# A change to a kernel

A Trainium2 kernel in raw Bass for eight cores. Each change is traced through the code before it is run; then its result is given, and at the end why.

## The inputs

From the reference program:

~~~python
kernel_name = 'mk_conv_preact_d4_conv_nhwc256_r4_4f69e1'
~~~

The reference program's inputs, by name, type and shape, before any split over the cores:

~~~text
x: float32 [2, 64, 64, 64]
L0_conv_kernel: float32 [3, 3, 2, 32, 64]
L0_conv_bias: float32 [64]
L1_conv_W: float32 [64, 64]
L2_conv_W: float32 [64, 64]
L3_conv_W_in: float32 [256, 64]
L3_conv_conv_w: float32 [128, 1, 4]
L3_conv_conv_b: float32 [128]
L3_conv_W_out: float32 [64, 128]
~~~

## The kernel

This version passes the check below. Parts that the changes do not touch are left out, as marked.

~~~python
from contextlib import ExitStack
import concourse.bass as bass
from concourse import mybir
F32 = mybir.dt.float32
F16 = mybir.dt.float16
U32 = mybir.dt.uint32
ALU = mybir.AluOpType
ACT = mybir.ActivationFunctionType
CORES = 8
B, IMG, C = 2, 64, 64
SHARES = CORES // B
T = IMG * IMG
HALVES = 2
HC = HALVES * C
HT = T // HALVES
HROWS = IMG // HALVES
QT = T // SHARES
SEAMS = SHARES
CTX = C // 2
LAYERS = 2
BANK = 512
CHUNKS = HT // BANK
TILES = T // 128
HTILES = HT // 128
DI = 128
TAPS = 4
GN_EPS = 1e-5
SIM_EPS = 1e-12
XN_SCALE = 256.0
P_SCALE = 2.0 ** 14
RELU_SCALE = P_SCALE ** 0.5 / XN_SCALE ** 2
T_SCALE = 16.0
EXPONENT = 0x7F800000
STEP_TILES = 4
GROUPS = T // BANK
PCOLS = STEP_TILES * BANK
COLUMNS = 2
QUAD = 32
QUADS = 128 // QUAD
LATER_GROUPS = {2: (6, 7, 4, 5), 4: (7, 6), 6: ()}
def blocks_in_order():
    order = []
    for g in range(0, GROUPS, COLUMNS):
        own = range(g, g + COLUMNS)
        inner = [(a, q) for a in own for q in own if q <= a]
        if g:
            inner.sort(key=lambda block: block[0] == block[1])
            order += inner + [(a, q) for a in LATER_GROUPS[g] for q in own]
        else:
            order += [(a, q) for q in own for a in range(q, CHUNKS)]
            order += [(a, q) for a in range(CHUNKS, GROUPS) for q in own]
    return order
BLOCKS = blocks_in_order()
STEPS = len(BLOCKS)
QUARTERED = [step for step, (a, g) in enumerate(BLOCKS) if a == g and COLUMNS <= g < GROUPS - COLUMNS]
TURNED = [step for step, (a, g) in enumerate(BLOCKS) if a != g or step in QUARTERED]
HALF_BANK = BANK // 2
HALF_TILES = STEP_TILES // 2
QUARTER = HALF_TILES * HALF_BANK
QUARTERED_COLS = PCOLS - QUARTER
AHEAD, MORE_AHEAD = 2, 3
TURN_LAG = 2
R_SLOTS, P_SLOTS, Q_SLOTS, TURN_SLOTS = 3, 4, 3, 4
PAIRS = (0, 2)
PARTIALS = [(0, a) for a in range(COLUMNS, GROUPS)] + [(2, 6), (2, 7), (4, 7)]
Y_BANKS = (4, 5, 4, 5, 6, 7, 4, 5)
Z_BANKS = (6, 7, 6, 7, 6, 7, 6, 7, 5)
def is_turned(step):
    return step in TURNED
def columns_of(step, tile):
    return HALF_BANK if step in QUARTERED and tile < HALF_TILES else BANK
def tiles_of(weights, step, e):
    if step not in QUARTERED:
        return weights[:, e * 2 * BANK:(e + 1) * 2 * BANK].rearrange("p (z c n) -> p z c n", z=HALF_TILES, c=2)
    if e == 0:
        return weights[:, 0:QUARTER].rearrange("p (z c n) -> p z c n", z=HALF_TILES, c=1)
    return weights[:, QUARTER:QUARTERED_COLS].rearrange("p (c z n) -> p z c n", z=HALF_TILES, c=2)
def made_cols(step):
    return slice(0, QUARTERED_COLS if step in QUARTERED else PCOLS)
def turned_before(step):
    return sum(k < step for k in TURNED)
def similar_until(step):
    return min(step + AHEAD + (step >= MORE_AHEAD), STEPS - 1) + 1
def squared_by_dve(step):
    return step == 0
def steps_done(kind, layer, step, others=False):
    return sum((kind(i) != others) * (layer + (i <= step)) for i in range(STEPS))
def partial_of(step):
    a, g = BLOCKS[step]
    first = g - g % COLUMNS
    return PARTIALS.index((first, a)) if (first, a) in PARTIALS else None
def sum_order():
    order = []
    for step in range(STEPS + TURN_LAG):
        if is_turned(step - TURN_LAG):
            a, g = BLOCKS[step - TURN_LAG]
            n = partial_of(step - TURN_LAG)
            order.append(("turned", step - TURN_LAG, ("y", a) if n is None else ("z", n)))
        if step < STEPS:
            order.append(("direct", step, ("y", BLOCKS[step][1])))
    return order
SUMS = sum_order()
FIRST_SUM = {to: (kind, step) for kind, step, to in reversed(SUMS)}
LAST_SUM = {to: (kind, step) for kind, step, to in SUMS}
EMPTIED = [[] for _ in range(STEPS)]
for kind, step, to in SUMS:
    if LAST_SUM[to] == (kind, step):
        EMPTIED[min(step + (TURN_LAG if kind == "turned" else 0) + 1, STEPS - 1)].append(to)
def group_of(to):
    return PARTIALS[to[1]][1] if to[0] == "z" else to[1]
LAST_TO = ("y", GROUPS - 1)
LAST_BANKS = (Y_BANKS[GROUPS - 1], PAIRS[0])
LAST_ADDED = {group_of(to): to for added in EMPTIED for to in added}
def bank_of(to):
    return (Z_BANKS if to[0] == "z" else Y_BANKS)[to[1]]
def bank_user_before(to):
    earlier = [other for other in FIRST_SUM if bank_of(other) == bank_of(to) and
               SUMS.index((*FIRST_SUM[other], other)) < SUMS.index((*FIRST_SUM[to], to))]
    return max(earlier, key=lambda other: SUMS.index((*FIRST_SUM[other], other)), default=None)
FIRST_KEYS = {a: step for step, (a, g) in reversed(list(enumerate(BLOCKS)))}
FIRST_QUERIES = {g: step for step, (a, g) in reversed(list(enumerate(BLOCKS)))}
NORMED = (3, 2, 0, 1)
VALUES_ORDER = (3, 2, 0, 1)
SQUARED_BY_ACT = (slice(0, BANK), slice(BANK, 2 * BANK), slice(2 * BANK, 2 * BANK + BANK // 2))
SQUARED_BY_DVE = (slice(3 * BANK, HT), slice(2 * BANK + BANK // 2, 3 * BANK))
LOW_AHEAD_OF_POOL = 2
SPREAD_BANKS = (4, 5)
VBATCH = 4
VALUE_BATCHES = HTILES // VBATCH
ROWS = BANK // IMG
LEAD = TAPS
STRIP_ROWS = HROWS + 2
TAP_ROWS = {0: 0, 2: CTX, 1: 2 * CTX}
CENTRE_ROW = 3 * CTX
NORM_PACK = 4
LAST_ROW = (HTILES // NORM_PACK - 1) * HALVES
CONST_WIDTHS = (128, HC, 128, LAST_ROW + 32, SEAMS)
START_WARM = 13
STRIPS_SHARED = 2
PLACED_WIDTHS = (3 * C, LAYERS * HC, 1)
WARM_PRODUCTS = ((0, 8), (10, 3), (6, 8), (10, 12))
OWN = 4
PIECE = QT // OWN
def half_of(h):
    return slice(h * C, (h + 1) * C)
def chunk(n):
    return slice(n * BANK, (n + 1) * BANK)
SHARED_COLS = [chunk(n) for n in range(CHUNKS - 1)] + [
    slice(HT - BANK, HT - BANK // 2), slice(HT - BANK // 2, HT)]
WITHIN_HALVES = (slice(0, BANK // 2), slice(BANK // 2, BANK))
SPARE_BANK = 5
def conv_bank(n, within):
    return SPARE_BANK if n == CHUNKS - 1 and within.start >= BANK // 2 else n
def own_piece(n):
    return slice(n * PIECE, (n + 1) * PIECE)
def strip_part(n):
    return 0 if n == 0 else n * ROWS + 2, (n + 1) * ROWS + 2
STRIP_INNER = slice(1, IMG - 1)
STRIP_EDGES = (
# ... lines 160 to 163 left out
class Chain:
    def __init__(self, eng, sem):
        self.eng, self.sem, self.n = eng, sem, 0
    def link(self, ins):
        self.n += 1
        ins.then_inc(self.sem, 1)
        self.eng.wait_ge(self.sem, self.n)
def build(nc, x, x_strips, constants, placed_weights, w_in, dw_w, dw_b, w_out, out):
    with ExitStack() as ctx:
        def sb(name, shape, dt=F32):
            return ctx.enter_context(nc.sbuf_tensor(name, shape, dt))
        def sem(name):
            return ctx.enter_context(nc.semaphore(name))
        X = sb("X", [HC, HT])
        Xn = sb("Xn", [HC, HT])
        Hn, Hsq = sb("Hn", [HC, HT]), sb("Hsq", [HC, HT])
        XS = sb("XS", [128, T], F16)
        XR = sb("XR", [128, T], F16)
        consts = sb("consts", [128, sum(CONST_WIDTHS)])
        starts = [sum(CONST_WIDTHS[:i]) for i in range(len(CONST_WIDTHS))]
        ident, quad_mean, strip_mean, tile_rows, mask = (
            consts[:, a:a + n] for a, n in zip(starts, CONST_WIDTHS))
        ones = sb("ones", [128, 128])
        placed = sb("placed", [128, sum(PLACED_WIDTHS)])
# ... lines 188 to 226 left out
        TW = sb("TW", [128, HALVES, HTILES, C])
        Rr = [sb(f"R{i}", [128, PCOLS])[:] for i in range(R_SLOTS)]
        Pp = [sb(f"P{i}", [128, PCOLS])[:] for i in range(P_SLOTS)]
        Pq = [sb(f"Pq{i}", [128, PCOLS])[:] for i in range(Q_SLOTS)]
        turned_P = sb("turned_P", [128, TURN_SLOTS, PCOLS])
        Pt = [turned_P[:, i, :] for i in range(TURN_SLOTS)]
        strips = turned_P[:].rearrange("p s n -> p (s n)")[:, 0:HALVES * STRIP_ROWS * IMG].rearrange(
            "p (h r w) -> p h r w", h=HALVES, w=IMG)
        strip = [strips[:, h] for h in range(HALVES)]
        seq = sb("seq", [2 * C, LEAD + QT])
        before = sb("before", [HC, TAPS - 1])
        Hs = sb("Hs", [2 * C, QT], F16)
        Su = [Xn[:, own_piece(n)] for n in range(OWN)]
        Sz = [Xn[:, own_piece(OWN + n)] for n in range(OWN)]
        Yg = [Hsq[:, own_piece(n)] for n in range(OWN)]
        PS = ctx.enter_context(nc.psum_tensor("PS", [128, 8, BANK], F32))
        def value_sums(v):
            return PS[:, v, :].rearrange("p (k h d) -> p h k d", h=HALVES, d=C)
        consts_loaded, placed_loaded, ssm_w_loaded = (
            sem(n) for n in ("consts_loaded", "placed_loaded", "ssm_w_loaded"))
        x_loaded = [sem(f"x_loaded{n}") for n in range(CHUNKS)]
        strip_loaded = [sem(f"strip_loaded{n}") for n in range(CHUNKS)]
        row_of_zeroed, rows_of_ready = sem("row_of_zeroed"), sem("rows_of_ready")
        ones_ready, eps_ready, seam_w_ready = sem("ones_ready"), sem("eps_ready"), sem("seam_w_ready")
        dve_step = sem("dve_step")
        wsq_ready, wnorm_ready, wstd_in, wstd_ready, wscaled_ready = (
            sem(n) for n in ("wsq_ready", "wnorm_ready", "wstd_in", "wstd_ready", "wscaled_ready"))
        wgate_ready, gate_lo_ready = sem("wgate_ready"), sem("gate_lo_ready")
        wtaps_ready, wtapsT_ready, w_last_ready = sem("wtaps_ready"), sem("wtapsT_ready"), sem("w_last_ready")
        stats_ready, gmean_ready, dev2_ready, gvar_ready, std_ready, norm_ready = (
            sem(n) for n in ("stats_ready", "gmean_ready", "dev2_ready", "gvar_ready", "std_ready", "norm_ready"))
        strip_dve_ready, strip_act_ready, conv_ready, x_updated = (
            sem(n) for n in ("strip_dve_ready", "strip_act_ready", "conv_ready", "x_updated"))
        h_ready, hsq_ready, hsq_dve_ready, n2_ready, n2max_ready, nrm_ready, inv_ready = (
            sem(n) for n in ("h_ready", "hsq_ready", "hsq_dve_ready", "n2_ready", "n2max_ready", "nrm_ready", "inv_ready"))
        bc_ready, xn_ready = sem("bc_ready"), sem("xn_ready")
        hi_ready = [sem(f"hi{h}_ready") for h in range(HALVES)]
        lo_ready = [sem(f"lo{h}_ready") for h in range(HALVES)]
        first_hi_crossed, first_lo_crossed = sem("first_hi_crossed"), sem("first_lo_crossed")
        keys_moved = [sem(f"keys{i}_moved") for i in range(CHUNKS)]
        queries_moved = [None] + [sem(f"queries{i}_moved") for i in range(1, GROUPS)]
        t_ready, tw_ready = sem("t_ready"), sem("tw_ready")
        s_ready, relu_done, sq_done, whole_ready, quads_turned, pv_done, turned_used, x_added, y_used, z_used = (
            sem(n) for n in ("s_ready", "relu_done", "sq_done", "whole_ready", "quads_turned", "pv_done", "turned_used",
                             "x_added", "y_used", "z_used"))
        last_half_summed = sem("last_half_summed")
        turned = [sem(f"turned{i}") for i in range(TURN_SLOTS)]
        def wait_squared(eng, layer, step):
            if squared_by_dve(step):
                eng.wait_ge(whole_ready, steps_done(squared_by_dve, layer, step))
            else:
                eng.wait_ge(sq_done, steps_done(squared_by_dve, layer, step, others=True))
        def nth_turned(layer, step):
            return layer * len(TURNED) + turned_before(step)
        def wait_turned(eng, n):
            eng.wait_ge(turned[n % TURN_SLOTS], 16 * QUADS * (n // TURN_SLOTS + 1))
        def wait_weights_used(eng, layer, step):
            if is_turned(step):
                eng.wait_ge(quads_turned, nth_turned(layer, step) + 1)
            eng.wait_ge(pv_done, layer * STEPS + step + 1)
        def wait_summed(eng, layer, to):
            kind, step = LAST_SUM[to]
            if kind == "turned":
                eng.wait_ge(turned_used, nth_turned(layer, step) + 1)
            else:
                eng.wait_ge(pv_done, layer * STEPS + step + 1)
        before_normed, before_ready, seq_first_ready, seq_second_ready, h_hi_ready, h_lo_ready = (
            sem(n) for n in ("before_normed", "before_ready", "seq_first_ready", "seq_second_ready", "h_hi_ready",
                             "h_lo_ready"))
        uz_ready, silu_done, gated_ready, o_ready, x_final, stored = (
            sem(n) for n in ("uz_ready", "silu_done", "gated_ready", "o_ready", "x_final", "stored"))
        block = ctx.enter_context(nc.Block())
        @block.sync
        def _(sp):
            for n in range(CHUNKS):
                sp.dma_start(X[:, chunk(n)], x[n]).then_inc(x_loaded[n], 16)
            sp.dma_start(consts[:], constants).then_inc(consts_loaded, 16)
            for n in range(CHUNKS):
                first, end = strip_part(n)
                sp.dma_start(strips[:, :, first:end, :], x_strips[:, :, first:end, :]).then_inc(strip_loaded[n], 16)
                if n == 0:
                    sp.dma_start(placed[:], placed_weights).then_inc(placed_loaded, 16)
            sp.dma_start(w_in_nat[:], w_in.rearrange("(s d) c -> d s c", s=2)).then_inc(ssm_w_loaded, 16)
            sp.dma_start(dw[:], dw_w.rearrange("d o k -> d (o k)")).then_inc(ssm_w_loaded, 16)
            sp.dma_start(dw_bias[:], dw_b.rearrange("(d o) -> d o", o=1)).then_inc(ssm_w_loaded, 16)
            sp.dma_start(w_out_nat[:], w_out).then_inc(ssm_w_loaded, 16)
            for layer in range(LAYERS):
                for i in range(1, CHUNKS):
                    own = chunk(i)
                    sp.wait_ge(lo_ready[0], layer * CHUNKS + i + 1)
                    sp.dma_start(XR[C:HC, own], XS[0:C, own]).then_inc(queries_moved[i], 16)
                    sp.dma_start(XR[0:C, own], XS[C:HC, own]).then_inc(queries_moved[i], 16)
                for i in range(CHUNKS):
                    cols = chunk(CHUNKS + i)
                    sp.wait_ge(hi_ready[1], layer * CHUNKS + i + 1)
                    sp.dma_start(XS[0:C, cols], XR[C:HC, cols]).then_inc(keys_moved[i], 16)
                    sp.wait_ge(lo_ready[1], layer * CHUNKS + i + 1)
                    sp.dma_start(XR[0:C, cols], XS[C:HC, cols]).then_inc(queries_moved[CHUNKS + i], 16)
                for step in TURNED:
                    n = nth_turned(layer, step)
                    slot = n % TURN_SLOTS
                    if n >= TURN_SLOTS:
                        sp.wait_ge(turned_used, n - TURN_SLOTS + 1)
                    sp.wait_ge(quads_turned, n + 1)
                    run = QUARTER // QUADS if step in QUARTERED else BANK
                    for q in range(QUADS):
                        sp.dma_start(Pt[slot][:, q * run:(q + 1) * run],
                                     Pq[n % Q_SLOTS][q * QUAD:(q + 1) * QUAD, 0:QUADS * run].rearrange(
                                         "r (b n) -> r b n", b=QUADS)).then_inc(turned[slot], 16)
            for n in range(OWN):
                sp.wait_ge(x_final, n + 1)
# ... lines 338 to 340 left out
        def _(pool):
# ... lines 342 to 344 left out
            for a in range(HTILES // NORM_PACK):
                view = row_of[:, a * NORM_PACK:(a + 1) * NORM_PACK, :].rearrange("r k (h c) -> r k h c", h=HALVES)
                nc.gpsimd.affine_select(out=view, in_=view, compare_op=ALU.not_equal, fill=1.0, base=-a * HALVES,
                                        pattern=[[-32, NORM_PACK], [-1, HALVES], [0, C]],
                                        channel_multiplier=1).then_inc(rows_of_ready, 1)
            pool.wait_ge(consts_loaded, 16)
            pool.wait_ge(placed_loaded, 16)
            for side, ky in enumerate((0, 2)):
                for k in range(SEAMS):
                    nc.gpsimd.tensor_tensor(conv_seam[:, side, k, :], conv_w[:, ky, :],
                                            mask[:, k:k + 1].to_broadcast([128, C]), ALU.mult).then_inc(seam_w_ready, 1)
            nc.gpsimd.tensor_tensor(w_sq[:], w_diag, w_diag, ALU.mult).then_inc(wsq_ready, 1)
            rows = half_of(1)
            for layer in range(LAYERS):
                pool.wait_ge(lo_ready[0], layer * CHUNKS + LOW_AHEAD_OF_POOL)
                for i in range(CHUNKS):
                    cols, at = chunk(i), chunk(CHUNKS + i)
                    pool.wait_ge(xn_ready, layer * CHUNKS + i + 1)
                    one = ones[rows, 0:1].to_broadcast([C, BANK])
                    nc.gpsimd.tensor_tensor(XR[rows, at], Xn[rows, cols], one, ALU.mult).then_inc(hi_ready[1], 1)
                    pool.wait_ge(hi_ready[1], layer * CHUNKS + i + 1)
                    nc.gpsimd.tensor_tensor(XS[rows, at], Xn[rows, cols], XR[rows, at], ALU.subtract).then_inc(
                        lo_ready[1], 1)
            other = half_of(1)
            pool.wait_ge(norm_ready, LAYERS + 2)
            nc.gpsimd.tensor_scalar(before[other, :], X[other, HT - (TAPS - 1):HT], gmean[other, 0:1], rstd[other, 0:1],
# ... lines 371 to 377 left out
        def _(act):
            def group_std(done):
                act.wait_ge(gmean_ready, done)
                nc.scalar.activation(dev2[:], PS[:, 6, 0:1], ACT.Square, bias=mv[:, 0:1], scale=-1.0).then_inc(dev2_ready, 1)
                act.wait_ge(gvar_ready, done)
                nc.scalar.activation(gstd[:], PS[:, 4, 0:1], ACT.Sqrt, bias=eps[:]).then_inc(std_ready, 1)
# ... lines 384 to 387 left out
            for n in range(CHUNKS):
                act.wait_ge(strip_loaded[n], 16)
                first, end = strip_part(n)
                for h in range(1 if n < STRIPS_SHARED else 0, HALVES):
                    part = strip[h][:, first:end, STRIP_INNER]
                    ins = nc.scalar.activation(part, part, ACT.Identity, bias=nshift[:], scale=rstd[:])
# ... lines 394 to 396 left out
            for layer in range(LAYERS):
                if layer == 1:
                    act.wait_ge(wtapsT_ready, 1)
                    nc.scalar.activation(w_taps[:].rearrange("p s d -> p (s d)"), PS[:, 3, 0:2 * DI], ACT.Copy)
                    nc.scalar.activation(gate_t[:], PS[0:C, 3, 2 * DI:3 * DI], ACT.Copy)
                    for half in (half_of(0), half_of(1)):
                        nc.scalar.activation(gate_hi[half, :], PS[0:C, 3, 2 * DI:3 * DI], ACT.Copy)
                    nc.scalar.activation(w_outT[:], PS[:, 3, 3 * DI:3 * DI + C], ACT.Copy).then_inc(w_last_ready, 1)
                group_std(layer + 2)
                act.wait_ge(norm_ready, layer + 2)
                for cols in SQUARED_BY_ACT:
                    nc.scalar.activation(Hsq[:, cols], X[:, cols], ACT.Square, bias=nshift[:],
                                         scale=rstd[:]).then_inc(hsq_ready, 1)
                for n, v in enumerate(VALUES_ORDER):
                    if n == 1:
                        act.wait_ge(n2max_ready, layer + 1)
                        nc.scalar.activation(nrm[:], n2[:], ACT.Sqrt).then_inc(nrm_ready, 1)
                    act.wait_ge(t_ready, layer * VALUE_BATCHES + n + 1)
                    nc.scalar.activation(TW[:, :, v * VBATCH:(v + 1) * VBATCH, :], value_sums(v), ACT.Copy).then_inc(
                        tw_ready, 1)
                def high_part(i):
                    act.wait_ge(xn_ready, layer * CHUNKS + i + 1)
                    cols = chunk(i)
                    nc.scalar.activation(XS[0:C, cols], Xn[0:C, cols], ACT.Copy).then_inc(hi_ready[0], 1)
                    if i == 0:
                        nc.scalar.activation(XR[C:HC, cols], Xn[0:C, cols], ACT.Copy).then_inc(first_hi_crossed, 1)
                def relu(step, parts=range(2)):
                    at = layer * STEPS + step
                    if at >= R_SLOTS:
                        wait_squared(act, *divmod(at - R_SLOTS, STEPS))
                    for e in parts:
                        bank = PAIRS[(at * 2 + e) % len(PAIRS)]
                        act.wait_ge(s_ready, at * 2 + e + 1)
                        cols = columns_of(step, e * HALF_TILES)
                        nc.scalar.activation(tiles_of(Rr[at % R_SLOTS], step, e),
                                             PS[:, bank:bank + 2, 0:cols].rearrange("p z (c n) -> p z c n", n=HALF_BANK),
                                             ACT.Relu, scale=RELU_SCALE).then_inc(relu_done, 1)
                def square(step):
                    at = layer * STEPS + step
                    act.wait_ge(relu_done, at * 2 + 2)
                    if at >= P_SLOTS:
                        wait_weights_used(act, *divmod(at - P_SLOTS, STEPS))
                    cols = made_cols(step)
                    nc.scalar.activation(Pp[at % P_SLOTS][:, cols], Rr[at % R_SLOTS][:, cols], ACT.Square).then_inc(sq_done, 1)
                for i in range(CHUNKS - 1):
                    high_part(i)
# ... lines 443 to 463 left out
        def _(dve):
# ... lines 465 to 486 left out
            def normalised(out_, in_, rows):
                return nc.vector.tensor_scalar(out_, in_, gmean[rows, 0:1], rstd[rows, 0:1], ALU.subtract, ALU.mult)
            def normalise_strips(n):
                dve.wait_ge(strip_loaded[n], 16)
                first, end = strip_part(n)
                if n < STRIPS_SHARED:
                    part = strip[0][:, first:end, STRIP_INNER]
                    normalised(part, part, slice(0, HC))
                for rows, edge in STRIP_EDGES:
                    part = strips[rows, :, first:end, edge]
                    ins = normalised(part, part, rows)
                ins.then_inc(strip_dve_ready, 1)
            def add_conv(n, cols):
                within = slice(cols.start - n * BANK, cols.stop - n * BANK)
                nc.vector.scalar_tensor_tensor(out=X[:, cols], in0=PS[:, conv_bank(n, within), within],
                                               scalar=conv_bias, in1=X[:, cols], op0=ALU.add,
                                               op1=ALU.add).then_inc(x_updated, 1)
            def scale_value_weights():
                flat = "p l n -> p (l n)"
                dve.wait_ge(wnorm_ready, 1)
                nc.vector.tensor_scalar(w_pow[:].rearrange(flat), PS[:, 4, 0:LAYERS * HC], 1e-30, None,
                                        ALU.max).then_inc(wstd_in, 1)
                dve.wait_ge(wstd_ready, 1)
                bits = w_pow[:].rearrange(flat).bitcast(U32)
                link(nc.vector.tensor_scalar(bits, bits, EXPONENT, None, ALU.bitwise_and))
                mirrored = w_sq[:].rearrange(flat).bitcast(U32)
                link(nc.vector.tensor_scalar(mirrored, bits, EXPONENT, None, ALU.bitwise_xor))
                nc.vector.scalar_tensor_tensor(out=w_scaled[:], in0=w_diag, scalar=T_SCALE / 2, in1=w_sq[:],
                                               op0=ALU.mult, op1=ALU.mult).then_inc(wscaled_ready, 1)
            def output_scales():
                dve.wait_ge(wscaled_ready, 1)
                for l in range(LAYERS):
                    ins = nc.vector.scalar_tensor_tensor(out=w_sq[:, l, :], in0=w_pow[:, l, :],
                                                         scalar=1.0 / (T_SCALE * P_SCALE), in1=ident,
                                                         op0=ALU.mult, op1=ALU.mult)
                link(ins)
                link(nc.vector.tensor_reduce(out=y_unscale[:], in_=w_sq[:], axis=mybir.AxisListType.X, op=ALU.add))
# ... lines 524 to 540 left out
            def split_gate():
                dve.wait_ge(w_last_ready, 1)
                for half in (half_of(0), half_of(1)):
                    nc.vector.tensor_tensor(gate_lo[half, :], gate_t[:], gate_hi[0:C, :], ALU.subtract).then_inc(
                        gate_lo_ready, 1)
            group_norm(1, mean_column=1, entries=CHUNKS)
# ... lines 547 to 559 left out
            for layer in range(LAYERS):
# ... lines 561 to 578 left out
                def unit_vectors(i):
                    dve.wait_ge(bc_ready, layer * CHUNKS + i + 1)
                    cols = chunk(i)
                    nc.vector.tensor_tensor(Xn[:, cols], PS[:, SPREAD_BANKS[i % 2], :], Hn[:, cols], ALU.mult).then_inc(
                        xn_ready, 1)
                def low_part(i):
                    rows, cols = half_of(0), chunk(i)
                    dve.wait_ge(hi_ready[0], layer * CHUNKS + i + 1)
                    nc.vector.tensor_tensor(XS[C:HC, cols], Xn[rows, cols], XS[rows, cols], ALU.subtract).then_inc(
                        lo_ready[0], 1)
                    if i == 0:
                        dve.wait_ge(lo_ready[0], layer * CHUNKS + 1)
                        nc.vector.tensor_copy(XR[rows, cols], XS[C:HC, cols]).then_inc(first_lo_crossed, 1)
# ... lines 592 to 597 left out
                def turn_quads(step):
                    at, n = layer * STEPS + step, nth_turned(layer, step)
                    wait_squared(dve, layer, step)
                    if n >= Q_SLOTS:
                        wait_turned(dve, n - Q_SLOTS)
                    tiles, first = (HALF_TILES, QUARTER) if step in QUARTERED else (STEP_TILES, 0)
                    squares = tiles * tiles * 128
                    nc.vector.transpose(
                        Pq[n % Q_SLOTS][:, 0:squares].rearrange("p (b j k r) -> p k j b r", b=QUADS, j=tiles, k=tiles),
                        Pp[at % P_SLOTS][:, first:first + squares].rearrange("p (k j r b) -> p k j b r", k=tiles, j=tiles,
                                                                             b=QUADS)
                    ).then_inc(quads_turned, 1)
                def whole_square(step):
                    at = layer * STEPS + step
                    dve.wait_ge(relu_done, at * 2 + 2)
                    if at >= P_SLOTS:
                        wait_weights_used(dve, *divmod(at - P_SLOTS, STEPS))
                    cols = made_cols(step)
                    relu = Rr[at % R_SLOTS][:, cols]
                    nc.vector.tensor_tensor(Pp[at % P_SLOTS][:, cols], relu, relu, ALU.mult).then_inc(whole_ready, 1)
                def add_to_image(group, bank, freed, part, within=slice(0, BANK)):
                    nonlocal added
                    first = group % CHUNKS * BANK
# ... lines 621 to 630 left out
                def add_sums(group):
                    wait_summed(dve, layer, ("y", group))
                    for part in range(2):
                        add_to_image(group, Y_BANKS[group], y_used, part)
                def add_partial(n):
                    wait_summed(dve, layer, ("z", n))
                    for part in range(2):
                        add_to_image(PARTIALS[n][1], Z_BANKS[n], z_used, part)
                def statistics(n):
                    return nc.vector.bn_stats(bn[:, n, :], X[:, SHARED_COLS[n]])
                def add_last_halves():
                    for n, within in enumerate(WITHIN_HALVES):
                        if n == 0:
                            dve.wait_ge(last_half_summed, layer + 1)
                        else:
                            dve.wait_ge(turned_used, (layer + 1) * len(TURNED))
                        for part in range(2):
                            add_to_image(GROUPS - 1, LAST_BANKS[n], y_used if n else None, part, within)
                        dve.wait_ge(x_added, added)
                        ins = statistics(CHUNKS - 1 + n)
                    return ins
# ... lines 652 to 688 left out
            def into_image(n):
                dve.wait_ge(o_ready, n + 1)
                nc.vector.tensor_tensor(X[own, own_piece(n)], PS[0:C, 4 + n, 0:PIECE], X[own, own_piece(n)],
                                        ALU.add).then_inc(x_final, 1)
# ... lines 693 to 700 left out
        def _(pe):
            mm = nc.tensor.matmul
            def keep_warm(products):
                for _ in range(products):
                    mm(PS[:, 7, 0:128], ones[:], ones[:], start=True, stop=True)
            def group_means(done, means=quad_mean):
                keep_warm(WARM_PRODUCTS[done - 1][0])
                pe.wait_ge(stats_ready, done)
                ins = mm(PS[:, 6, 0:1], quad_mean, mv[:, 0:1], start=True, stop=True)
                if means is not quad_mean:
                    ins = mm(PS[:, 6, 1:2], means, mv[:, 0:1], start=True, stop=True)
                ins.then_inc(gmean_ready, 1)
                mm(PS[:, 4, 0:1], means, mv[:, 1:2], start=True, stop=False)
                pe.wait_ge(dev2_ready, done)
                mm(PS[:, 4, 0:1], means, dev2[:], start=False, stop=True).then_inc(gvar_ready, 1)
                keep_warm(WARM_PRODUCTS[done - 1][1])
            pe.wait_ge(ones_ready, 1)
# ... lines 718 to 721 left out
            for n in range(CHUNKS):
# ... lines 723 to 728 left out
                def operand(h, ky, cols):
                    first = n * ROWS + ky + cols.start // IMG
                    return strip[h][:, first:first + (cols.stop - cols.start) // IMG, :].rearrange("p r w -> p (r w)")
                def taps(h, ky, cols, weights, start=False, stop=False):
                    return mm(PS[half_of(h), conv_bank(n, cols), cols], weights, operand(h, ky, cols), start=start, stop=stop)
                for cols in [slice(0, BANK)] if n < CHUNKS - 1 else WITHIN_HALVES:
# ... lines 735 to 740 left out
                    if touched.start < touched.stop:
                        pe.wait_ge(seam_w_ready, 2 * SEAMS)
                        for h in range(HALVES):
                            seam = (h * CHUNKS + n + 1) // 2 % SEAMS
                            taps(h, seam_ky, touched, conv_seam[:, 0 if seam_above else 1, seam, :])
                    for h in range(HALVES):
                        ins = taps(h, full_ky, cols, conv_w[:, full_ky, :], stop=True)
                    ins.then_inc(conv_ready, 1)
                if n == 0:
                    pe.wait_ge(wsq_ready, 1)
                    mm(PS[:, 4, 0:LAYERS * HC], ones[:], w_sq[:].rearrange("p l n -> p (l n)"), start=True,
                       stop=True).then_inc(wnorm_ready, 1)
            def transpose_last_weights():
                pe.wait_ge(wtaps_ready, 1)
                for s in range(2):
                    nc.tensor.transpose(PS[:, 3, s * DI:(s + 1) * DI],
                                        w_taps_nat[:, 2 * s:2 * s + 2, :].rearrange("d t c -> d (t c)"), ident)
                pe.wait_ge(wgate_ready, 1)
                nc.tensor.transpose(PS[0:C, 3, 2 * DI:3 * DI], gate_nat[:], ident)
                nc.tensor.transpose(PS[:, 3, 3 * DI:3 * DI + C], w_out_nat[:], ident[0:C, 0:C]).then_inc(
                    wtapsT_ready, 1)
            for layer in range(LAYERS):
# ... lines 763 to 765 left out
                def values(v):
                    for i in range(VBATCH):
                        k = v * VBATCH + i
                        ins = mm(PS[:, v, i * HC:(i + 1) * HC],
                                 Hn[:, k * 128:(k + 1) * 128], w_scaled[:, layer, :], start=True, stop=True)
                    ins.then_inc(t_ready, 1)
                def spread(i):
                    if i >= 2:
                        pe.wait_ge(xn_ready, layer * CHUNKS + i - 1)
                    for k in range(STEP_TILES):
                        ins = mm(PS[:, SPREAD_BANKS[i % 2], k * 128:(k + 1) * 128], row_of[:, i * STEP_TILES + k, :], inv[:],
                                 start=True, stop=True)
                    ins.then_inc(bc_ready, 1)
                if layer == 0:
# ... lines 780 to 782 left out
                def wait_normed(v):
                    pe.wait_ge(h_ready, layer * len(NORMED) + NORMED.index(v) + 1)
                def squared_norms(cols, start=False, stop=False):
                    for k in range(cols.start // 128, cols.stop // 128):
                        at = LAST_ROW - k // NORM_PACK * HALVES
                        rows = slice(k % NORM_PACK * 32, (k % NORM_PACK + 1) * 32)
                        ins = mm(PS[rows, 7, 0:128], tile_rows[:, at:at + 32], Hsq[:, k * 128:(k + 1) * 128],
                                 start=start, stop=stop)
                    return ins
# ... lines 792 to 801 left out
                pe.wait_ge(hsq_ready, (layer + 1) * len(SQUARED_BY_ACT))
                squared_norms(SQUARED_BY_ACT[2], stop=True)
                pe.wait_ge(hsq_dve_ready, (layer + 1) * len(SQUARED_BY_DVE))
                squared_norms(SQUARED_BY_DVE[1], stop=True).then_inc(n2_ready, 1)
                for v in other_values:
                    wait_normed(v)
# ... lines 808 to 811 left out
                def similarities(step):
                    a, g = BLOCKS[step]
                    at = layer * STEPS + step
                    if step == FIRST_KEYS[a]:
                        half, i = divmod(a, CHUNKS)
                        pe.wait_ge(lo_ready[half], layer * CHUNKS + i + 1)
                        if half == 1:
                            pe.wait_ge(keys_moved[i], (layer + 1) * 16)
                    if step == FIRST_QUERIES[g]:
                        if g == 0:
                            pe.wait_ge(first_hi_crossed, layer + 1)
                            pe.wait_ge(first_lo_crossed, layer + 1)
                        else:
                            pe.wait_ge(queries_moved[g], (layer + 1) * (32 if g < CHUNKS else 16))
                    for jj in range(STEP_TILES):
                        pair = at * 2 + jj // 2
                        bank = PAIRS[pair % len(PAIRS)] + jj % 2
                        if jj % 2 == 0 and step * 2 + jj // 2 >= len(PAIRS):
                            pe.wait_ge(relu_done, pair - len(PAIRS) + 1)
                        if step == 0 and jj == 0:
                            pe.wait_ge(tw_ready, (layer + 1) * VALUE_BATCHES)
                        j = a * STEP_TILES + jj
                        keys, cols = XS[:, j * 128:(j + 1) * 128], columns_of(step, jj)
                        queries = slice(g * BANK, g * BANK + cols)
                        mm(PS[:, bank, 0:cols], keys, XS[:, queries], start=True, stop=False)
                        ins = mm(PS[:, bank, 0:cols], keys, XR[:, queries], start=False, stop=True)
                        if jj % 2 == 1:
                            ins.then_inc(s_ready, 1)
                def values_of(group, tile):
                    return divmod(group * STEP_TILES + tile, HTILES)
                def wait_bank(kind, step, to):
                    if FIRST_SUM[to] != (kind, step):
                        return
                    earlier = bank_user_before(to)
                    if earlier is not None:
                        kind, n = earlier
                        pe.wait_ge(*((z_used, layer * len(PARTIALS) + n + 1) if kind == "z" else
                                     (y_used, layer * GROUPS + n + 1)))
                    elif layer:
                        pe.wait_ge(y_used, layer * GROUPS)
                def weighted_sums(step):
                    a, g = BLOCKS[step]
                    at, to = layer * STEPS + step, ("y", g)
                    wait_squared(pe, layer, step)
                    if step == 0:
                        pe.wait_ge(xn_ready, (layer + 1) * CHUNKS)
                    wait_bank("direct", step, to)
                    first, last = FIRST_SUM[to] == ("direct", step), LAST_SUM[to] == ("direct", step)
                    for nth, jj in enumerate([2, 3, 0, 1] if step in QUARTERED else range(STEP_TILES)):
                        half, tile = values_of(a, jj)
                        sums = PS[half_of(jj % 2), Y_BANKS[g], 0:columns_of(step, jj)]
                        ins = mm(sums.rearrange("p (c n) -> p c n", n=HALF_BANK), TW[:, half, tile, :],
                                 tiles_of(Pp[at % P_SLOTS], step, jj // HALF_TILES)[:, jj % HALF_TILES], start=(first and nth < 2),
                                 stop=(last and nth >= STEP_TILES - 2))
                    ins.then_inc(pv_done, 1)
                def turned_sums(step):
                    a, g = BLOCKS[step]
                    n, partial = nth_turned(layer, step), partial_of(step)
                    to = ("y", a) if partial is None else ("z", partial)
                    bank = bank_of(to)
                    wait_turned(pe, n)
                    wait_bank("turned", step, to)
                    first, last = FIRST_SUM[to] == ("turned", step), LAST_SUM[to] == ("turned", step)
                    tiles = HALF_TILES if step in QUARTERED else STEP_TILES
                    cols = slice(BANK - tiles * 128, BANK)
                    for jj in range(tiles):
                        half, tile = values_of(g, jj)
                        keys = Pt[n % TURN_SLOTS][:, 0:tiles * tiles * 128].rearrange(
                            "p (q j k r) -> p j k q r", q=QUADS, j=tiles, r=QUAD)[:, jj]
                        ins = mm(PS[half_of(jj % 2), bank, cols].rearrange("p (k q r) -> p k q r", q=QUADS, r=QUAD),
                                 TW[:, half, tile, :], keys, start=(first and jj < 2), stop=(last and jj >= tiles - 2))
                    ins.then_inc(turned_used, 1)
                def last_sums():
                    turned_step, step = STEPS - 1 - TURN_LAG, STEPS - 1
                    n, at = nth_turned(layer, turned_step), layer * STEPS + step
                    wait_bank("turned", turned_step, LAST_TO)
                    wait_squared(pe, layer, step)
                    pe.wait_ge(relu_done, (layer + 1) * STEPS * 2)
                    for bank, cols in zip(LAST_BANKS, WITHIN_HALVES):
                        for jj in range(STEP_TILES):
                            half, tile = values_of(BLOCKS[step][0], jj)
                            ins = mm(PS[half_of(jj % 2), bank, cols], TW[:, half, tile, :],
                                     Pp[at % P_SLOTS][:, jj * BANK + cols.start:jj * BANK + cols.stop], start=(jj < 2),
                                     stop=False)
                    ins.then_inc(pv_done, 1)
                    wait_turned(pe, n)
                    tiles = BANK // HALVES // 128
                    for half_bank, (bank, cols) in enumerate(zip(LAST_BANKS, WITHIN_HALVES)):
                        for jj in range(STEP_TILES):
                            half, tile = values_of(BLOCKS[turned_step][1], jj)
                            keys = Pt[n % TURN_SLOTS].rearrange(
                                "p (q j k r) -> p j k q r", q=QUADS, j=STEP_TILES, r=QUAD)[:, jj]
                            ins = mm(PS[half_of(jj % 2), bank, cols].rearrange("p (k q r) -> p k q r", q=QUADS, r=QUAD),
                                     TW[:, half, tile, :], keys[:, half_bank * tiles:(half_bank + 1) * tiles],
                                     start=False, stop=(jj >= STEP_TILES - 2))
                        ins.then_inc(turned_used if half_bank else last_half_summed, 1)
                for step in range(STEPS - 1):
                    for similar in range(similar_until(step - 1) if step else 0, similar_until(step)):
                        similarities(similar)
                    if is_turned(step - TURN_LAG):
                        turned_sums(step - TURN_LAG)
                    weighted_sums(step)
                last_sums()
                pe.wait_ge(y_used, layer * GROUPS + Y_BANKS.index(7) + 1)
            group_means(LAYERS + 2)
            pe.wait_ge(w_last_ready, 1)
            pe.wait_ge(gate_lo_ready, 2)
            pe.wait_ge(before_ready, 2)
            def out_product(n):
                pe.wait_ge(gated_ready, n + 1)
                mm(PS[0:C, 4 + n, 0:PIECE], w_outT[:], Yg[n], start=True, stop=True).then_inc(o_ready, 1)
            for n in range(OWN):
                pe.wait_ge(seq_first_ready, n + 1)
                pe.wait_ge(seq_second_ready, n + 1)
                at = LEAD - 1 + n * PIECE
                for s in range(2):
                    mm(PS[:, n, 0:PIECE], w_taps[:, s, :], seq[:, at - 2 * s:at - 2 * s + PIECE], start=(s == 0),
                       stop=(s == 1))
                pe.wait_ge(h_lo_ready, n + 1)
                mm(PS[:, n, PIECE:2 * PIECE], gate_hi[:], Hs[:, own_piece(n)], start=True, stop=False)
                mm(PS[:, n, PIECE:2 * PIECE], gate_lo[:], Hs[:, own_piece(n)], start=False, stop=True).then_inc(uz_ready, 1)
                if n >= 2:
                    out_product(n - 2)
            for n in range(OWN - 2, OWN):
                out_product(n)
_WEIGHTS = ['L3_conv_W_in', 'L3_conv_conv_w', 'L3_conv_conv_b', 'L3_conv_W_out']
def kernel(**inputs):
    import numpy as _np
    import concourse.bacc as _bacc
    from concourse import mybir as _mybir
    from concourse.bass_utils import run_bass_kernel_spmd as _run
    x = _np.asarray(inputs["x"])
    turn = IMG // SHARES
    weights = {f"in_{name}_dram": _np.ascontiguousarray(inputs[name]) for name in _WEIGHTS}
    group_of = _np.arange(HC) % C // 2
    strip_group = _np.concatenate([_np.arange(CTX)] * 3 + [_np.arange(CTX, C)]) // 2
# ... lines 948 to 958 left out
    diagonal = _np.zeros((HC, LAYERS, HC), dtype=x.dtype)
    for l, w in enumerate(sim_w):
        for h in range(HALVES):
            diagonal[half_of(h), l, half_of(h)] = w
    bias = _np.concatenate([conv_b] * HALVES)[:, None]
    placed = _np.concatenate([taps.reshape(128, -1), diagonal.reshape(HC, -1), bias], axis=1).astype(x.dtype)
    cores = []
    for core in range(CORES):
        b, q = divmod(core, SHARES)
        turned = _np.roll(x[b], -q * turn, axis=0)
        rows = turned.reshape(HALVES, HT, C).transpose(0, 2, 1).reshape(HC, HT)
        strips = _np.zeros((128, HALVES, STRIP_ROWS, IMG), dtype=x.dtype)
        for h in range(HALVES):
            near = _np.take(turned, range(h * HROWS - 1, (h + 1) * HROWS + 1), axis=0, mode="wrap").transpose(2, 0, 1)
            strips[TAP_ROWS[0]:TAP_ROWS[0] + CTX, h, :, 1:] = near[:CTX, :, :-1]
            strips[TAP_ROWS[1]:TAP_ROWS[1] + CTX, h] = near[:CTX]
# ... lines 975 to 977 left out
        seams[:, (SHARES - q) % SHARES] = 0.0
        by_chunks = rows.reshape(HC, CHUNKS, BANK).transpose(1, 0, 2)
        cores.append({"in_x_dram": _np.ascontiguousarray(by_chunks), "in_strips_dram": strips,
                      "in_constants_dram": _np.concatenate(fixed + [seams], axis=1),
                      "in_placed_dram": placed, **weights})
    nc = _bacc.Bacc("TRN2", target_bir_lowering=False, num_devices=CORES)
    args = [nc.dram_tensor(name, a.shape, _mybir.dt.from_np(a.dtype), kind="ExternalInput").ap()
            for name, a in cores[0].items()]
    args.append(nc.dram_tensor("out_0_dram", (C, QT), _mybir.dt.float32, kind="ExternalOutput").ap())
# ... lines 987 to 991 left out
~~~

## The check

Each version is built for the chip and then run in the instruction-level simulator with its race detector on. The run must end, and the outputs must be finite and agree with the reference within bounds. A version can fail by a data race, a semaphore race, a deadlock, NaN or inf, wrong values, a read of memory that it has not written, or a refusal by the build. The simulator fills memory that was never written with NaN and refuses most reads of bytes that still belong to an earlier tile.

## Change 1, to the kernel above

~~~diff
--- before.py
+++ after.py
@@ -52,7 +52,7 @@
     return order
 BLOCKS = blocks_in_order()
 STEPS = len(BLOCKS)
-QUARTERED = [step for step, (a, g) in enumerate(BLOCKS) if a == g and COLUMNS <= g < GROUPS - COLUMNS]
+QUARTERED = [step for step, (a, g) in enumerate(BLOCKS) if a == g]
 TURNED = [step for step, (a, g) in enumerate(BLOCKS) if a != g or step in QUARTERED]
 HALF_BANK = BANK // 2
 HALF_TILES = STEP_TILES // 2
@@ -105,7 +105,8 @@
 EMPTIED = [[] for _ in range(STEPS)]
 for kind, step, to in SUMS:
     if LAST_SUM[to] == (kind, step):
-        EMPTIED[min(step + (TURN_LAG if kind == "turned" else 0) + 1, STEPS - 1)].append(to)
+        emptied_at = step + (TURN_LAG if kind == "turned" else 0) + 1
+        EMPTIED[emptied_at if emptied_at < STEPS - 3 else STEPS - 1].append(to)
 def group_of(to):
     return PARTIALS[to[1]][1] if to[0] == "z" else to[1]
 LAST_TO = ("y", GROUPS - 1)
@@ -269,7 +270,7 @@
         s_ready, relu_done, sq_done, whole_ready, quads_turned, pv_done, turned_used, x_added, y_used, z_used = (
             sem(n) for n in ("s_ready", "relu_done", "sq_done", "whole_ready", "quads_turned", "pv_done", "turned_used",
                              "x_added", "y_used", "z_used"))
-        last_half_summed = sem("last_half_summed")
+        last_half_summed, last_but_one_summed = sem("last_half_summed"), sem("last_but_one_summed")
         turned = [sem(f"turned{i}") for i in range(TURN_SLOTS)]
         def wait_squared(eng, layer, step):
             if squared_by_dve(step):
@@ -286,7 +287,9 @@
             eng.wait_ge(pv_done, layer * STEPS + step + 1)
         def wait_summed(eng, layer, to):
             kind, step = LAST_SUM[to]
-            if kind == "turned":
+            if to == ("y", GROUPS - COLUMNS):
+                eng.wait_ge(last_but_one_summed, layer + 1)
+            elif kind == "turned":
                 eng.wait_ge(turned_used, nth_turned(layer, step) + 1)
             else:
                 eng.wait_ge(pv_done, layer * STEPS + step + 1)
@@ -880,31 +883,46 @@
                             "p (q j k r) -> p j k q r", q=QUADS, j=tiles, r=QUAD)[:, jj]
                         ins = mm(PS[half_of(jj % 2), bank, cols].rearrange("p (k q r) -> p k q r", q=QUADS, r=QUAD),
                                  TW[:, half, tile, :], keys, start=(first and jj < 2), stop=(last and jj >= tiles - 2))
-                    ins.then_inc(turned_used, 1)
+                    if step == STEPS - 2:
+                        ins.then_inc(last_but_one_summed, 1)
+                    else:
+                        ins.then_inc(turned_used, 1)
                 def last_sums():
                     turned_step, step = STEPS - 1 - TURN_LAG, STEPS - 1
                     n, at = nth_turned(layer, turned_step), layer * STEPS + step
+                    turned_sums(STEPS - 2)
                     wait_bank("turned", turned_step, LAST_TO)
                     wait_squared(pe, layer, step)
                     pe.wait_ge(relu_done, (layer + 1) * STEPS * 2)
-                    for bank, cols in zip(LAST_BANKS, WITHIN_HALVES):
-                        for jj in range(STEP_TILES):
+                    for c, bank in enumerate(LAST_BANKS):
+                        for jj in range(c * HALF_TILES, STEP_TILES):
                             half, tile = values_of(BLOCKS[step][0], jj)
-                            ins = mm(PS[half_of(jj % 2), bank, cols], TW[:, half, tile, :],
-                                     Pp[at % P_SLOTS][:, jj * BANK + cols.start:jj * BANK + cols.stop], start=(jj < 2),
-                                     stop=False)
+                            weights = tiles_of(Pp[at % P_SLOTS], step, jj // HALF_TILES)[:, jj % HALF_TILES]
+                            ins = mm(PS[half_of(jj % 2), bank, WITHIN_HALVES[c]], TW[:, half, tile, :], weights[:, c],
+                                     start=(jj - c * HALF_TILES < 2), stop=False)
                     ins.then_inc(pv_done, 1)
                     wait_turned(pe, n)
-                    tiles = BANK // HALVES // 128
-                    for half_bank, (bank, cols) in enumerate(zip(LAST_BANKS, WITHIN_HALVES)):
+                    for c, bank in enumerate(LAST_BANKS):
                         for jj in range(STEP_TILES):
                             half, tile = values_of(BLOCKS[turned_step][1], jj)
                             keys = Pt[n % TURN_SLOTS].rearrange(
                                 "p (q j k r) -> p j k q r", q=QUADS, j=STEP_TILES, r=QUAD)[:, jj]
-                            ins = mm(PS[half_of(jj % 2), bank, cols].rearrange("p (k q r) -> p k q r", q=QUADS, r=QUAD),
-                                     TW[:, half, tile, :], keys[:, half_bank * tiles:(half_bank + 1) * tiles],
-                                     start=False, stop=(jj >= STEP_TILES - 2))
-                        ins.then_inc(turned_used if half_bank else last_half_summed, 1)
+                            sums = PS[half_of(jj % 2), bank, WITHIN_HALVES[c]]
+                            ins = mm(sums.rearrange("p (k q r) -> p k q r", q=QUADS, r=QUAD), TW[:, half, tile, :],
+                                     keys[:, c * HALF_TILES:(c + 1) * HALF_TILES], start=False,
+                                     stop=(c == 0 and jj >= STEP_TILES - 2))
+                        if c == 0:
+                            ins.then_inc(last_half_summed, 1)
+                    n = nth_turned(layer, step)
+                    wait_turned(pe, n)
+                    for jj in range(HALF_TILES):
+                        half, tile = values_of(BLOCKS[step][1], jj)
+                        keys = Pt[n % TURN_SLOTS][:, 0:QUARTER].rearrange(
+                            "p (q j k r) -> p j k q r", q=QUADS, j=HALF_TILES, r=QUAD)[:, jj]
+                        sums = PS[half_of(jj % 2), LAST_BANKS[1], WITHIN_HALVES[1]]
+                        ins = mm(sums.rearrange("p (k q r) -> p k q r", q=QUADS, r=QUAD), TW[:, half, tile, :], keys,
+                                 start=False, stop=True)
+                    ins.then_inc(turned_used, 3)
                 for step in range(STEPS - 1):
                     for similar in range(similar_until(step - 1) if step else 0, similar_until(step)):
                         similarities(similar)
~~~

### Trace

1. Hunks in order.
- `QUARTERED` drops its bounds on g, so every diagonal block is quartered. `TURNED`, `columns_of`, `tiles_of`, `made_cols` and `SUMS` follow.
- `EMPTIED` sends every index at or above STEPS-3 to STEPS-1.
- A semaphore `last_but_one_summed` is added.
- `wait_summed` uses it for ("y", 6).
- `turned_sums` for step STEPS-2 increments it instead of `turned_used`.
- `last_sums` calls `turned_sums(STEPS - 2)`, reads quartered weights, adds a turned product for the last step, and ends with `turned_used` +3.

2. Block list. GROUPS=8, CHUNKS=4. Steps 0-6 are (0,0),(1,0),(2,0),(3,0),(1,1),(2,1),(3,1); 7-14 are (4..7, 0/1); 15-17 are (3,2),(2,2),(3,3); 18-25 are a=6,7,4,5 with 2,3; 26-28 are (5,4),(4,4),(5,5); 29-32 are (7,4),(7,5),(6,4),(6,5); 33-35 are (7,6),(6,6),(7,7). STEPS=36. `QUARTERED` becomes 0,4,16,17,27,28,34,35. `TURNED` becomes all 36 steps (32 before), so `nth_turned(layer, step)` = 36*layer+step.

3. Is step 0's data complete? QUARTER=2*256=512 and QUARTERED_COLS=1536. `similarities(0)` writes 256 columns for tiles 0,1 and 512 for tiles 2,3. `relu` reads `0:cols` and writes Rr 0:512, then 512:1536. `whole_square` uses `made_cols`, 0:1536. `turn_quads` reads `first:first + squares` = 512:1024. In the layout "(c z n)" that is c=0, both z: keys 2,3 against queries 0..255. Every byte read is written, so no NaN fill enters.

4. Accumulation at y0. `weighted_sums(0)` goes [2,3,0,1] with `start` for nth<2: tiles 2 and 3 open the partition halves 0:64 and 64:128 at full width, then tiles 0,1 add on 0:256. `turned_sums(0)` runs at step 2, not first, on cols 256:512 of bank 4. For y1, FIRST_SUM is turned 1 (step 3, full width), then direct 4, and turned 4 at step 6. The start flag clears a whole bank on the written quadrants, and each group's first writes cover the full width, so the later partial writes add onto set bits.

5. Symmetry. XS holds high over low parts and XR the crossed ones. XS·XS plus XS·XR is hi·hi+lo·lo+hi·lo+lo·hi, symmetric in key and query. Turning keys 2,3 × queries 0..255 gives keys 0,1 × queries 256..511, exactly what the quartered block omits.

6. `turned_used` count. Main-loop steps 2..34 call `turned_sums(0..32)`: 33 increments. Turned 34 goes to `last_but_one_summed`; turned 33 gives only `last_half_summed`; the end adds 3. Total 36 = len(TURNED), and layer 1 ends at 72. SP waits n-3: n=35 needs 32; n=36 needs 33 (slot 0, last user 32, counted); n=37 needs 34, met only by the jump to 36, after turned 33, 34 and 35. Turning 34 before 33 therefore frees no slot early. The slot semaphore threshold 64*(n//4+1) matches four DMAs of 16 per use; n=36 gives slot 0, threshold 640, its tenth use.

7. Is +3 on a matmul legal? The Trainium skill's overview says compute semaphores increment by 1. It names no refusal of a larger engine increment, and no printed line shows one, so some doubt remains. In behaviour the jump 33→36 skips no threshold, since all waits are at-or-above.

8. `EMPTIED`. LAST_SUM: z8 is turned 30, index 33, now 35; y5 is direct 32, index 33, now 35; y4 is direct 31, index 32, kept; y6 is turned 34, index 37→35; y7 is turned 35→35. In SUMS order EMPTIED[35]=[z8,y5,y6,y7]. The y order 0..7 and z order 0..8 hold, so waits by count still name the right release. `LAST_ADDED` still ends with y5, y6, y7 for groups 5, 6, 7. The consuming Vector loop and part of `add_to_image` are left out.

9. Can the delayed z8 deadlock? PE in `last_sums` calls `turned_sums(34)` first, needing DVE's `turn_quads(34)` and SP's DMA. That transpose waits on square 34 and turned 31 only. Then `wait_bank` for y7 (bank 5, preceding user z8) wants z_used ≥ 9*layer+9. DVE's z8 add waits turned_used ≥ 36*layer+31, already reached. The y5 add waits pv_done ≥ 36*layer+33, reached. The y6 add waits `last_but_one_summed` ≥ layer+1, issued before PE waits for z8. Among these three adds there is no cycle in either order within step 35.

10. Last products. `tiles_of` for e=0 gives [p, z=2, c=1, n=256], so `[:, jj%2][:, 0]` is legal; e=1 gives c=2. Bank 5: tiles 0..3, cols 0:256, start at jj=0,1. Bank 0: `range(2, 4)`, index c=1, start at jj=2,3 by `jj - c * HALF_TILES < 2`. These are different partition halves, each opened once. Turned 33 adds tiles k 0:2 to bank 5 and 2:4 to bank 0, all of group 6's values. Turned 35 reads Pt 0:512 with j=2, adding group 7's tiles 0,1 on 256:512 of bank 0. All query-key pairs are covered once.

11. PSUM conflicts. The first bank 0 write follows `pe.wait_ge(relu_done, (layer + 1) * STEPS * 2)`, so ScalarE has finished reading. After `last_half_summed` PE writes only bank 0 while DVE reads bank 5. DVE reads bank 0 only at turned_used ≥ 36*(layer+1), carried by the last matmul; matmuls complete in program order. For y6, bank 4's last writer is turned 34, whose matmul increments the semaphore DVE waits on. Keep-warm in bank 7 still follows y_used ≥ 8*layer+6, i.e. y5 added.

12. Weight slots. `wait_weights_used` now waits on both quads_turned and pv_done for all steps. Square at=4 needs both at 1; at=39 needs 36 and 36. pv_done in `last_sums` precedes turned 33 and 35, which read Pt, not Pp. Pq slot n%3 is protected by `wait_turned(dve, n - Q_SLOTS)`; n=36 waits on 33, which does not need PE's later work.

13. Start of a layer. Turned 0 is now needed at PE position 2, and SP reaches it after all its queries and keys moves. Those need xn_ready, Pool's high and low parts and lo_ready[0] ≥ 4. Direct 0 already needs all xn_ready, and similarities(3), issued at position 1, needs the fourth low part. The strips sharing slots 0..2 of turned_P were last read by conv matmuls ahead of similarities(0), so the first DMA into slot 0 is ordered after them.

14. Weighing. No fault appears in printed lines. The riskiest accesses are PE's early `turned_sums(34)` and the +3 release; the first is closed by `last_but_one_summed` for y6, the second by SP's threshold 34 being unreachable before the final matmul. The remaining doubt is the unseen Vector loop around step 35 and the increment of 3. The forecast is a pass.

Verdict before the run: it passes the check (chance of passing: 80 in 100).

### Result

The version passed the check. It also gave the right result on a Trainium2 chip.

## Why change 1 passed

A near version failed with a data race:

~~~text
PsumBankConflict: PSUM bank conflict (core 0): PE WRITE(PS) and the earlier DVE READ(PS) both use PSUM bank 5, partitions 0-31, and nothing orders them: the earlier instruction is DVE instruction #150 and engine PE is only synchronized with DVE instructions through #148.
[cut]
~~~

From that version to this one:

~~~diff
--- before.py
+++ after.py
@@ -892,5 +892,5 @@
                     n, at = nth_turned(layer, turned_step), layer * STEPS + step
                     turned_sums(STEPS - 2)
-                    wait_bank("direct", step, LAST_TO)
+                    wait_bank("turned", turned_step, LAST_TO)
                     wait_squared(pe, layer, step)
                     pe.wait_ge(relu_done, (layer + 1) * STEPS * 2)
~~~

The place most easily broken is the opening of y7's sum. In `last_sums` the rewritten loop first writes `LAST_BANKS[0]`, bank 5. The bank's previous user is z8, because `Z_BANKS[8]` and `Y_BANKS[7]` are both 5, and DVE reads z8 out of it. The new `EMPTIED` rule moves z8's add from index 33 to 35, close to that write.

The guard is `wait_bank("turned", turned_step, LAST_TO)`. `SUMS` lists turned step 33 before direct step 35, so `FIRST_SUM[LAST_TO]` is `("turned", 33)`. The call therefore waits for `z_used` at 9*layer + 9.

The near version passes `"direct", step`. `if FIRST_SUM[to] != (kind, step): return` then returns at once, and the call gives PE no wait on `z_used`. Its message is the result: a PE write and an earlier DVE read of bank 5, partitions 0-31, with PE synchronised only through DVE #148 while the read is #150. That #150 is a z8 add is likely; the message does not name it. That two engines must not meet in one bank and quadrant unordered is the Trainium skill's rule (PSUM) as well as the message's. The guard already stood in the passing kernel.

The trace in hindsight. Step 9 touches the real risk: it names z8 as bank 5's previous user and the `z_used` wait, though only to rule out a deadlock. It does not show that the arguments match `FIRST_SUM`, and step 14 ranks other accesses as riskiest.

Step 4 is false in "each group's first writes cover the full width". y7 opens with 256 columns in each of two banks: 0:256 of bank 5 and 256:512 of bank 0. Step 10 has this right.

The result settles the `turned_used` increment of 3 from step 7: it builds, simulates and gave the right result on the chip. It also settles the unseen Vector loop around step 35, on which steps 8 and 9 partly rested.

To carry over. When a sum's last steps are reordered or the add that empties its PSUM bank is delayed, check that the guard before the bank's first write is called with the exact key it compares against, since a mismatched key here silently skips the wait.
